# A change to a kernel

A Trainium2 kernel in Tile. Each change is traced through the code before it is run; then its result is given, and at the end why.

## The inputs

From the reference program:

~~~python
kernel_name = 'mk_gnn_resnorm_d4_gnn_r16_b4ee9a'
~~~

The reference program's inputs, by name, type and shape:

~~~text
x: float32 [6250, 128]
src: int32 [200000]
dst: int32 [200000]
edge_attr_3: float32 [200000, 3]
edge_weight1: float32 [200000, 1]
L0_gnn_t_emb: float32 [128]
L0_gnn_g1: float32 [128]
L0_gnn_bn1: float32 [128]
L0_gnn_W1: float32 [128, 128]
L0_gnn_b1: float32 [128]
L0_gnn_Wt1: float32 [128, 128]
L0_gnn_bt1: float32 [128]
L0_gnn_g2: float32 [128]
L0_gnn_bn2: float32 [128]
L0_gnn_W2: float32 [128, 128]
L0_gnn_b2: float32 [128]
L0_gnn_Wt2: float32 [128, 128]
L0_gnn_bt2: float32 [128]
L1_gnn_W: float32 [128, 128]
L1_gnn_att_src: float32 [4, 32]
L1_gnn_att_dst: float32 [4, 32]
L1_gnn_bias: float32 [128]
L2_gnn_Wq: float32 [128, 128]
L2_gnn_bq: float32 [128]
L2_gnn_Wk: float32 [128, 128]
L2_gnn_bk: float32 [128]
L2_gnn_Wv: float32 [128, 128]
L2_gnn_bv: float32 [128]
L2_gnn_We1: float32 [128, 1]
L2_gnn_be1: float32 [128]
L2_gnn_We2: float32 [8, 128]
L2_gnn_be2: float32 [8]
L2_gnn_Wo: float32 [128, 128]
L2_gnn_bo: float32 [128]
L2_gnn_ln_g: float32 [128]
L2_gnn_ln_b: float32 [128]
L3_gnn_W_msg: float32 [256, 128]
L3_gnn_b_msg: float32 [128]
L3_gnn_W_upd: float32 [256, 128]
L3_gnn_b_upd: float32 [128]
~~~

## The kernel

This version passes the check below. Parts that the changes do not touch are left out, as marked.

~~~python
import math
from contextlib import ExitStack
import concourse.bass as bass
import concourse.tile as tile
from concourse import mybir
from concourse._compat import with_exitstack
from concourse.masks import make_identity
F32 = mybir.dt.float32
I32 = mybir.dt.int32
BF16 = mybir.dt.bfloat16
AF = mybir.ActivationFunctionType
# ... lines 12 to 17 stand in the diff
P = 128
N = 6250
E = 200000
C = 128
NB = 49
NL = N - (NB - 1) * P
NK = NB + 1
T = 1568
TL = E - (P - 1) * T
G = 4
GE = G * P
NG = (P * T + NK * (GE - 1)) // GE
NC = NG * G
# ... lines 31 to 43 stand in the diff
    def pool(self, stack, name, bufs=1, space=None):
        kw = {} if space is None else {"space": space}
        return stack.enter_context(self.tc.tile_pool(name=name, bufs=bufs, **kw))
    def row(self, pool, ap, n, name):
        t = pool.tile([P, n], F32, name=name)
        self.nc.sync.dma_start(t, bass.AP(tensor=ap.tensor, offset=ap.offset, ap=[[0, P], [1, n]]))
        return t
    def col(self, pool, ap, name):
        t = pool.tile([P, 1], F32, name=name)
        self.nc.sync.dma_start(t, bass.AP(tensor=ap.tensor, offset=ap.offset, ap=[[1, P], [1, 1]]))
# ... lines 54 to 58 left out
    def weight_t(self, pool, ap, name):
        nc, n = self.nc, ap.shape[0]
        t = pool.tile([P, n], F32, name=name)
        with self.tc.tile_pool(name="wt", bufs=1) as sb, self.tc.tile_pool(name="wtp", bufs=1, space=PSUM) as ps:
# ... lines 63 to 70 left out
    def edges(self, cols, g, u):
        return cols[:, bass.ds((g + u) * G, G)]
    def block(self, table, g, u, engines=(DVE,)):
        return self.nc.values_load(
            table[0:1, bass.ds(g + u, 1)],
            engines=list(engines),
            min_val=0,
            max_val=NK - 1,
            skip_runtime_bounds_check_because="it is clamped where it is made",
# ... lines 80 to 82 left out
        st = pool.tile([P, G], I32, name=name + "_idx")
# ... lines 84 to 114 left out
        st = pool.tile([P, NB, 6], F32, name="ln_st")
# ... lines 116 to 151 left out
    def constants(self):
        nc = self.nc
        c = self.const = self.pool(self.ctx, "const")
        self.ident = c.tile([P, P], F32, name="ident")
        make_identity(nc, self.ident)
        self.iota = c.tile([P, P], F32, name="iota")
        nc.gpsimd.iota(self.iota, pattern=[[1, P]], base=0, channel_multiplier=0, allow_small_or_imprecise_dtypes=True)
        self.ones = c.tile([P, P], F32, name="ones")
        nc.vector.memset(self.ones, 1.0)
# ... lines 161 to 179 stand in the diff
        nc.gpsimd.iota(low, pattern=[[0, 1]], base=0, channel_multiplier=1)
        nc.vector.tensor_single_scalar(low, low, 15, op=ALU.bitwise_and)
        nc.vector.tensor_scalar(self.spare, low, -1.0, float(NONE - LAST), op0=ALU.mult, op1=ALU.add)
        self.any = c.tile([P, 1], F32, name="any")
        nc.vector.tensor_scalar_add(self.any, self.node, -float(LAST))
        odd = c.tile([P, 1], I32, name="odd")
        nc.gpsimd.iota(odd, pattern=[[0, 1]], base=0, channel_multiplier=1)
        nc.vector.tensor_single_scalar(odd, odd, 1, op=ALU.bitwise_and)
        self.sign = c.tile([P, 1], F32, name="sign")
        nc.vector.tensor_scalar(self.sign, odd, -2.0, 1.0, op0=ALU.mult, op1=ALU.add)
    def pcol(self):
        t = self.const.tile([P, 1], F32, name="pcol")
        self.nc.gpsimd.iota(t, pattern=[[0, 1]], base=0, channel_multiplier=1, allow_small_or_imprecise_dtypes=True)
        return t
    def given(self, pool, ap, pad, dtype, name):
        nc = self.nc
        t = pool.tile([P, T], dtype, name=name)
        nc.vector.memset(t, pad)
# ... lines 198 to 205 stand in the diff
            pool, mpool, pa, pb = with_
            n = a.shape[1] * a.shape[2] if len(a.shape) == 3 else a.shape[1]
            def like(pool, name):
                t = pool.tile([P, n], F32, name=name)
# ... lines 210 to 212 left out
            nc.scalar.copy(t, pa)
        nc.vector.tensor_tensor(out=lo, in0=a, in1=b, op=ALU.min)
        nc.vector.tensor_tensor(out=hi, in0=a, in1=b, op=ALU.max)
        if with_ is not None:
            nc.vector.copy_predicated(pa, m.bitcast(I32), pb)
            nc.vector.copy_predicated(pb, m.bitcast(I32), t)
# ... lines 219 to 229 stand in the diff
                d[:, :], d, 13, None, op0=ALU.logical_shift_left
            )
# ... lines 232 to 287 stand in the diff
            if load is not None:
                cl = sb.tile([P, M], F32, name="cl")
                wk = self.pool(st, "swk", 2)
                early = st.enter_context(ExitStack())
                mk = self.pool(early, "smk", 2, PSUM)
            def step(f, g, cols, d, l, mirror=False):
# ... lines 294 to 296 left out
                if load is not None:
                    w = [wk, mk, *self.pairs(l[:, cols], d)]
# ... lines 299 to 303 left out
            def turned(f, l, hf):
                out = []
                for a, name in ((f, "turn"), (l, "turn_l")):
                    if a is None:
                        continue
                    p = psa.tile([P, HM], F32, name=name)
                    for q in range(HB):
                        nc.tensor.transpose(
                            p[:, q * P : (q + 1) * P], a[:, hf * HM + q * P : hf * HM + (q + 1) * P], self.ident
                        )
# ... lines 314 to 324 stand in the diff
            psa = self.pool(st, "spa", 2, PSUM)
            for k in range(12, 19):
                j = k - 12
                d = 1 << j
                for hf, cols in enumerate(halves):
                    ps = turned(cur, load, hf)
                    p = ps[0]
                    o = tmp.tile([P, HM // 2], F32, name="other")
                    w = None
                    if load is not None:
                        nc.scalar.copy(cl[:, cols], ps[1])
                    if k < 18:
                        pv = p.rearrange("p (m e s d) -> p m e s d", e=2, s=2, d=d)
                        ov = o.rearrange("p (m e d) -> p m e d", e=2, d=d)
                        to = ca[:, cols].rearrange("p (m e s d) -> p m e s d", e=2, s=2, d=d)
# ... lines 340 to 373 left out
                ends = []
                for hf, cols in enumerate(halves):
# ... lines 376 to 383 left out
                    nc.scalar.copy(ov, b)
                    if load is not None:
                        nc.scalar.copy(load[:, cols], ps[1])
                    ends.append((a, ov))
                for hf, cols in enumerate(halves):
                    a, ov = ends[hf]
                    w = None if load is None else (wk, mk, *self.pairs(load[:, cols], 64))
                    self.swap(a, ov, *self.pairs(nxt[:, cols], 64), w)
                    u, v = nxt, cur
                    for q in range(5, -1, -1):
# ... lines 394 to 400 stand in the diff
        b = pool.tile([P, M], BF16, name="pl_b")
        nc.vector.tensor_single_scalar(d, k, LAST, op=ALU.bitwise_and)
        nc.vector.tensor_scalar(v, d, float(LAST), -200.0, op0=ALU.is_equal, op1=ALU.mult)
# ... lines 404 to 472 stand in the diff
        key = sc.tile([P, P * QB], F32, name="key")
        with ExitStack() as st:
            sb = self.pool(st, "so")
            zero = sb.tile([P, NB * P], F32, name="zero")
# ... lines 477 to 492 stand in the diff
                nc.gpsimd.iota(
                    pos, pattern=[[1, M]], base=0, channel_multiplier=M, allow_small_or_imprecise_dtypes=True
                )
                run = sb.tile([P, M], F32, name="run")
                cnt = sb.tile([P, M], F32, name="cnt")
                nc.vector.tensor_mul(cnt, ne[:, :M], pos)
                nc.vector.tensor_tensor_scan(run, cnt, cnt, 0.0, op0=ALU.max, op1=ALU.max)
                ps = self.pool(s2, "srp", 1, PSUM)
                pr = ps.tile([1, P], F32, name="pr")
                nc.tensor.transpose(pr, run[:, M - 1 : M], self.ident)
# ... lines 503 to 513 left out
                pt = self.pool(s2, "srt", 3, PSUM)
                keyv = key.rearrange("p (r q) -> p q r", q=QB)
                numv = num.rearrange("p (r q) -> p q r", q=QB)
                for q in range(0, QB, 4):
                    for a, to, eng in ((kx[:, 1:], keyv, "v"), (cnt, numv, "a")):
                        p = pt.tile([P, 4, P], F32, name="to_c2")
                        for k in range(4):
                            nc.tensor.transpose(p[:, k, :], a[:, (q + k) * P : (q + k + 1) * P], self.ident)
                        if eng == "v":
                            nc.vector.tensor_copy(to[:, q : q + 4, :], p)
                        else:
                            nc.scalar.activation(to[:, q : q + 4, :], p, AF.Copy, scale=-1.0)
# ... lines 526 to 543 stand in the diff
                    )
                    t2 = sb.tile([P, n], I32, name="t2")
# ... lines 546 to 560 stand in the diff
                        d = nc.gpsimd.indirect_dma_start(
                            out=cells,
                            out_offset=bass.IndirectOffsetOnAxis(ap=adr[:, q : q + 1], axis=0),
                            in_=num[:, q : q + 1],
                            in_offset=None,
# ... lines 566 to 606 stand in the diff
            ps = self.pool(st, "dgp", 1, PSUM)
            mk = self.pool(st, "dgm", 6)
            d = self.given(sb, i["dst"], PADKEY, I32, "dg_d")
            b = sb.tile([P, T], BF16, name="dg_b")
            l = sb.tile([P, T], F32, name="dg_l")
            t = sb.tile([P, T], I32, name="dg_t")
            nc.vector.tensor_single_scalar(t, d, 7, op=ALU.logical_shift_right)
            nc.vector.tensor_copy(b, t)
            nc.vector.tensor_single_scalar(t, d, P - 1, op=ALU.bitwise_and)
            nc.vector.tensor_copy(l, t)
            it = sb.tile([P, P], BF16, name="dg_i")
            nc.vector.tensor_copy(it, self.iota)
            W = T // 8
            p = ps.tile([P, NB], F32, name="dg_ps")
            for q in range(0, T, W):
                m = sb.tile([P, NB, W], BF16, name="dg_m", bufs=2)
                for k in range(NB):
                    nc.vector.tensor_scalar(m[:, k, :], b[:, q : q + W], float(k), None, op0=ALU.is_equal)
                for k in range(W):
                    oh = mk.tile([P, P], BF16, name="dg_oh")
# ... lines 627 to 633 stand in the diff
            sb = self.pool(st, "mm", 2)
            ps = self.pool(st, "mmp", 4, PSUM)
            for b in range(NB + len(stages)):
                if b < NB:
# ... lines 638 to 652 left out
        st = pool.tile([P, 6], F32, name="nm_st")
# ... lines 654 to 666 left out
        held = {}
# ... lines 668 to 677 left out
    def layer0(self, x, deg, front):
        nc, i = self.nc, self.i
        with ExitStack() as st:
# ... lines 681 to 705 left out
            with self.tc.tile_pool(name="l0n", bufs=1) as ln:
                self.layernorm(ln, x, h, gain1, bn1)
            self.dense(h, [(w1, lambda b, p: nc.vector.tensor_scalar_mul(hw[:, b, :], p, dinv[:, b : b + 1]))])
            tmp = self.pool(st, "l0t", 3)
            ps = self.pool(st, "l0q", 2, PSUM)
            def first(b, p):
# ... lines 712 to 716 left out
            def second(b, p):
# ... lines 718 to 731 left out
    def layer1_front(self, pool):
# ... lines 733 to 737 left out
        def begin(st):
            cs = self.pool(st, "l1c")
            w = self.weight(cs, i["L1_gnn_W"], "w")
            both = cs.tile([P, 2, C], F32, name="both")
# ... lines 742 to 751 left out
            tmp = cs.tile([P, 2, C], F32, name="l1_tmp")
# ... lines 753 to 770 left out
        return begin
    def layer1(self, x, deg, edges):
        nc, i = self.nc, self.i
        H, D = 4, 34
# ... lines 775 to 781 stand in the diff
            acc = sb.tile([P, NK, H * D], F32, name="acc")
            av = acc[:, :NB, :].rearrange("p b (h d) -> p b h d", d=D)
            nc.gpsimd.memset(acc, 0.0)
            acc_f = acc.rearrange("p b f -> p (b f)")
            tab_f = tab.rearrange("p b k h -> p (b k h)")
            with ExitStack() as s2:
                cs = self.pool(s2, "l1k")
                hsel = cs.tile([BH, H], F32, name="hsel")
                nc.gpsimd.iota(
                    hsel, pattern=[[1, H]], base=BH, channel_multiplier=-1, allow_small_or_imprecise_dtypes=True
                )
                hi = cs.tile([BH, H], I32, name="hi")
# ... lines 794 to 797 left out
                nc.gpsimd.iota(
                    gsel, pattern=[[-H, BG]], base=0, channel_multiplier=1, allow_small_or_imprecise_dtypes=True
# ... lines 800 to 804 left out
                with self.tc.tile_pool(name="l1s", bufs=1, space=PSUM) as ps:
# ... lines 806 to 819 left out
                def fetch(t):
# ... lines 821 to 823 left out
                    for u in range(BG):
# ... lines 825 to 838 left out
                        blk = self.block(table, g, 0)
# ... lines 840 to 844 left out
                    to = bp.tile([P, BC, 2 * H], F32, name="to")
# ... lines 846 to 851 left out
                def greatest(t, got, to):
                    nonlocal run
                    g0 = t * BG
                    fl = bp.tile([BH, GE + 1], F32, name="fl")
# ... lines 856 to 865 left out
                    sc = bp.tile([P, G, BG, H], F32, name="sc")
# ... lines 867 to 928 left out
                def sums(t, got, wt, fo):
                    for u in range(BG):
# ... lines 931 to 941 left out
                        sc = wk.tile([P, H], F32, name="scale")
                        nc.vector.tensor_scalar_add(sc, p[:, H * D :], 1.0)
                        blk = self.block(table, g, 0)
# ... lines 945 to 948 left out
                NT = NG // BG
                cur = fetch(0)
                for t in range(NT):
                    got, to = cur
                    top, old = greatest(t, got, to)
                    wt, fo = weights(t, got, to, top, old)
                    if t + 1 < NT:
                        cur = fetch(t + 1)
                    sums(t, got, wt, fo)
            with ExitStack() as s2:
                cs = self.pool(s2, "l1e")
                bias = self.row(cs, i["L1_gnn_bias"], C, "bias")
# ... lines 961 to 971 left out
                for b in range(NB):
                    hv = h[:, b, :].rearrange("p (h d) -> p h d", h=H)
                    shape = [P, H, F]
                    nc.vector.tensor_mul(
                        hv,
                        hr[:, b, :].rearrange("p (h d) -> p h d", d=D)[:, :, :F],
                        own[:, b, :].unsqueeze(2).to_broadcast(shape),
                    )
                    nc.vector.tensor_add(hv, hv, av[:, b, :, :F])
                    nc.vector.tensor_mul(hv, hv, r[:, b, :].unsqueeze(2).to_broadcast(shape))
                nc.vector.tensor_add(h, h, bias[:, None, :].to_broadcast([P, NB, C]))
# ... lines 983 to 985 left out
    def layer2(self, x, edges):
        nc, i = self.nc, self.i
        H, D = 8, C // 8
        W = H * (D + 1)
# ... lines 990 to 996 stand in the diff
            rows = dram.tile([NB * P, R], F32, name="kv_rows")
            NT = NG // BG
            w1 = self.col(sb, i["L2_gnn_We1"], "w1")
# ... lines 1000 to 1017 left out
            begin = sb.tile([NT, 2], I32, name="begin")
# ... lines 1019 to 1062 left out
            def load(g0):
# ... lines 1064 to 1109 left out
                pb = pb1.tile([P, GE], F32, name="pb")
# ... lines 1111 to 1193 left out
            bf = wk.tile([NT, 2], F32, name="bf")
# ... lines 1195 to 1211 left out
            pr = pb1.tile([P, GE], F32, name="pb")
# ... lines 1213 to 1223 left out
        with self.tc.tile_pool(name="cut", bufs=1) as sb:
# ... lines 1225 to 1239 left out
    def layer2_end(self, x, acc, scale, H, D):
        nc, i = self.nc, self.i
        shape = [P, NB, C]
        with ExitStack() as s2:
# ... lines 1244 to 1262 left out
            def add(b, p):
# ... lines 1264 to 1266 left out
            with self.tc.tile_pool(name="l2n", bufs=1) as ln:
# ... lines 1268 to 1270 left out
    def layer3(self, x, deg):
        nc, i = self.nc, self.i
        with ExitStack() as st:
# ... lines 1274 to 1278 left out
            both = sb.tile([P, 2 * C], F32, name="w_both")
# ... lines 1280 to 1292 left out
            tmp = self.pool(st, "l3t", 3)
            ps = self.pool(st, "l3q", 2, PSUM)
            full = {}
            def end(b, p):
                v = full[b] = tmp.tile([P, C], F32, name="full", bufs=4)
# ... lines 1298 to 1307 left out
            self.product(y, end, self.projection(tmp, ps, x, both, take))
    def run(self, layers=4):
        nc, i = self.nc, self.i
        x = self.const.tile([P, NB, C], F32, name="x")
        nc.vector.memset(x[:, NB - 1, :], 0.0)
        full = (NB - 1) * P
        nc.sync.dma_start(x[:, : NB - 1, :], i["x"][:full, :].rearrange("(b p) f -> p b f", p=P))
        nc.sync.dma_start(x[:NL, NB - 1, :], i["x"][full:, :])
        self.rows = self.pool(self.ctx, "rows", 1, DRAM).tile([NB * P, C], F32, name="rows")
        oc = self.pool(self.ctx, "out")
        dram = self.pool(self.ctx, "edges", 1, DRAM)
        with ExitStack() as held:
# ... lines 1320 to 1328 stand in the diff
                self.layer1(x, deg, into)
        if layers > 2:
            self.layer2(x, outof)
        if layers > 3:
            self.layer3(x, deg)
# ... lines 1334 to 1358 left out
~~~

## The check

Each version is built for the chip and then run in the instruction-level simulator with its race detector on. The run must end, and the outputs must be finite and agree with the reference within bounds. A version can fail by a data race, a semaphore race, a deadlock, NaN or inf, wrong values, a read of memory that it has not written, or a refusal by the build. The simulator fills memory that was never written with NaN and refuses most reads of bytes that still belong to an earlier tile. Tile gives a tile its slot at its first write; tiles of one tag take their slots in the order in which the code first writes them, while other ready work may be reordered; a deadlock over slots is found when the kernel is built. The race detector takes semaphore waits and drains, with what follows from them, as order. Queue order serves between TensorE's matmuls and transposes, except in the row-tile case below; on another engine it does not order a compute instruction's write after an earlier compute instruction's read, whatever the distance. It also counts as data races, when nothing orders them, two engines on one PSUM bank and 32-partition quadrant, reads included; two matmuls from different row tiles of one tiling mode into one bank and quadrant; and two Pool instructions in which different Q7 cores both read or both write the same 16 partitions, the cores being counted from each operand's start partition. A wait on an engine's compute instruction covers its earlier compute instructions. Most reads of SBUF or PSUM bytes last written under another tensor's name are refused, padding included.

## Change 1, to the kernel above

~~~diff
--- before.py
+++ after.py
@@ -12,6 +12,7 @@
 ALU = mybir.AluOpType
 AX = mybir.AxisListType
 DVE = mybir.EngineType.DVE
+SP = mybir.EngineType.SP
 ACT = mybir.EngineType.Activation
 PSUM = bass.MemoryType.PSUM
 DRAM = bass.MemoryType.DRAM
@@ -31,13 +32,14 @@
 U = 9
 M = 2048
 QB = M // P
+NS = (E + P - 1) // P
 KEYBIT = 0x40000000
 LAST = 8191
 NONE = NB * P - 1
 PADKEY = NB * P + P - 1
 PADLOC = -73.0
 BIG = 1e30
-assert NL + 16 <= P and NG % U == 0 and T + NB * G <= M and NC <= P * QB
+assert NL + 16 <= P and NG % U == 0 and NC <= P * QB and T <= M
 class Gnn:
     def __init__(self, ctx, tc, ins, out):
         self.ctx, self.tc, self.nc, self.i, self.out = ctx, tc, tc.nc, ins, out
@@ -161,19 +163,20 @@
         self.before = c.tile([P, P], F32, name="before")
         self.node = self.pcol()
         nc.vector.tensor_scalar(self.before, self.iota, self.node, None, op0=ALU.is_gt)
-        self.place = c.tile([P, NB, G], F32, name="place")
-        nc.gpsimd.iota(
-            self.place, pattern=[[0, NB], [P, G]], base=0, channel_multiplier=1, allow_small_or_imprecise_dtypes=True
-        )
-        self.fill = c.tile([P, NB, G], I32, name="fill")
-        nc.gpsimd.iota(self.fill, pattern=[[1, NB], [0, G]], base=0, channel_multiplier=0)
+        self.begins = c.tile([P, NB], F32, name="begins")
+        nc.gpsimd.iota(self.begins.bitcast(I32), pattern=[[1, NB]], base=0, channel_multiplier=0)
         nc.vector.tensor_scalar(
-            self.fill,
-            self.fill,
+            self.begins.bitcast(I32),
+            self.begins.bitcast(I32),
             20,
-            KEYBIT | (P - 1) << 13 | LAST,
+            KEYBIT | (1 << 20) - 1,
             op0=ALU.logical_shift_left,
             op1=ALU.bitwise_or,
+        )
+        nc.vector.tensor_scalar_mul(self.begins, self.begins, -1.0)
+        self.groups4 = c.tile([P, 4 * P], F32, name="groups4")
+        nc.gpsimd.iota(
+            self.groups4, pattern=[[1, 4 * P]], base=0, channel_multiplier=0, allow_small_or_imprecise_dtypes=True
         )
         self.spare = c.tile([P, 1], F32, name="spare")
         low = c.tile([P, 1], I32, name="low4")
@@ -198,8 +201,6 @@
         nc.sync.dma_start(t[: P - 1, :], ap[: (P - 1) * T].rearrange("(p t) -> p t", t=T))
         nc.sync.dma_start(t[P - 1 : P, :TL], ap[(P - 1) * T :].rearrange("(p t) -> p t", p=1))
         return t
-    def groups(self):
-        return self.tc.For_i(0, NG, U)
     def swap(self, a, b, lo, hi, with_=None):
         nc = self.nc
         if with_ is not None:
@@ -219,11 +220,11 @@
     def pairs(self, ap, d):
         v = ap.rearrange("p (m two d) -> p m two d", two=2, d=d)
         return v[:, :, 0, :], v[:, :, 1, :]
-    def keys(self, sb, ps, first, second, beside):
+    def keys(self, sb, first, second):
         nc, i = self.nc, self.i
         k = sb.tile([P, M], F32, name="k0")
         ki = k.bitcast(I32)
-        with self.tc.tile_pool(name="ks", bufs=1) as tmp, self.tc.tile_pool(name="km", bufs=3) as mk:
+        with self.tc.tile_pool(name="ks", bufs=1) as tmp:
             d = self.given(tmp, i[first], LAST, I32, "kd")
             s = self.given(tmp, i[second], LAST, I32, "ksrc")
             nc.vector.tensor_scalar(
@@ -232,56 +233,101 @@
             nc.vector.tensor_tensor(out=s, in0=s, in1=d, op=ALU.bitwise_or)
             nc.vector.tensor_single_scalar(ki[:, :T], s, KEYBIT, op=ALU.bitwise_or)
             nc.vector.memset(ki[:, T:], KEYBIT | LAST << 13 | LAST)
-            nc.vector.tensor_single_scalar(d, d, 20, op=ALU.logical_shift_right)
-            bf = tmp.tile([P, T], BF16, name="kb")
-            nc.vector.tensor_copy(bf, d)
-            if beside:
-                w = P
-                cs = tmp.tile([P, NB], F32, name="kcs")
-                for b in range(0, NB, 7):
-                    m = mk.tile([P, 7, T], BF16, name="kmask7", bufs=1)
-                    for q in range(7):
-                        nc.vector.tensor_scalar(m[:, q, :], bf, float(b + q), None, op0=ALU.is_equal)
-                    nc.vector.tensor_reduce(out=cs[:, b : b + 7], in_=m, axis=AX.X, op=ALU.add)
-            else:
-                one = tmp.tile([P, 1], BF16, name="kone")
-                nc.vector.memset(one, 1.0)
-                w = T // 14
-                cp = ps.tile([w, NB], F32, name="kcp")
-                for b in range(NB):
-                    m = mk.tile([P, T], BF16, name="kmask")
-                    nc.vector.tensor_scalar(m, bf, float(b), None, op0=ALU.is_equal)
-                    for q in range(14):
-                        nc.tensor.matmul(
-                            cp[:, b : b + 1], m[:, q * w : (q + 1) * w], one, start=q == 0, stop=q == 13
-                        )
-                cs = tmp.tile([w, NB], F32, name="kcs")
-                nc.vector.tensor_copy(cs, cp)
-            tp = ps.tile([P, NB], F32, name="ktp")
-            nc.tensor.matmul(tp, self.ones[:w, :], cs, start=True, stop=True)
-            r = tmp.tile([P, NB], I32, name="kr")
-            nc.vector.tensor_scalar(r, tp, -1.0, float(1 << 20), op0=ALU.mult, op1=ALU.add)
-            nc.vector.tensor_single_scalar(r, r, GE - 1, op=ALU.bitwise_and)
-            rf = tmp.tile([P, NB], F32, name="krf")
-            nc.vector.tensor_copy(rf, r)
-            need = tmp.tile([P, NB, G], F32, name="kneed")
-            nc.vector.tensor_tensor(
-                out=need, in0=self.place, in1=rf.unsqueeze(2).to_broadcast([P, NB, G]), op=ALU.is_lt
+        return k
+    def counts(self, pool, k):
+        nc = self.nc
+        c = pool.tile([P, NK], F32, name="counts")
+        nc.vector.memset(c[:, 0:1], float(M))
+        with self.tc.tile_pool(name="ct", bufs=1) as tmp:
+            junk = tmp.tile([P, M], BF16, name="ct_sign")
+            for b in range(NB):
+                nc.scalar.activation(
+                    junk, k, AF.Sign, bias=self.begins[:, b : b + 1], accum_out=c[:, b + 1 : b + 2]
+                )
+        return c
+    def plan(self, pool, c, table):
+        nc = self.nc
+        begin = pool.tile([1, 4 * P], I32, name="pn_begin")
+        blk = pool.tile([P, M // GE], F32, name="pn_blk")
+        fill = pool.tile([P, M // GE], I32, name="pn_fill")
+        with ExitStack() as st:
+            tmp = self.pool(st, "pn")
+            ps = self.pool(st, "pnp", 1, PSUM)
+            both = tmp.tile([P, NB], F32, name="pn_both")
+            nc.vector.tensor_sub(both, c[:, :NB], c[:, 1:])
+            pl = ps.tile([NB, 2], F32, name="pn_len")
+            nc.tensor.matmul(pl[:, 0:1], both, self.ones[:, 0:1], start=True, stop=True)
+            n = tmp.tile([NB, 1], I32, name="pn_n")
+            nc.vector.tensor_scalar(n, pl[:, 0:1], 0.5, float(GE - 1), op0=ALU.mult, op1=ALU.add)
+            nc.vector.tensor_single_scalar(n, n, GE.bit_length() - 1, op=ALU.logical_shift_right)
+            nf = tmp.tile([NB, 1], F32, name="pn_nf")
+            nc.vector.tensor_copy(nf, n)
+            w = tmp.tile([NB, 2], F32, name="pn_w")
+            nc.vector.memset(w[:, 0:1], 1.0)
+            ln = tmp.tile([NB, 1], F32, name="pn_ln")
+            nc.vector.tensor_scalar_mul(ln, pl[:, 0:1], 0.5)
+            nc.vector.scalar_tensor_tensor(w[:, 1:2], nf, -float(GE), ln, op0=ALU.mult, op1=ALU.add)
+            nc.tensor.matmul(pl[:, 1:2], self.before[:NB, :NB], nf, start=True, stop=False)
+            nc.tensor.matmul(pl[:, 1:2], self.ident[:NB, :NB], nf, start=False, stop=True)
+            e = tmp.tile([NB, 1], F32, name="pn_e")
+            nc.vector.tensor_copy(e, pl[:, 1:2])
+            m = tmp.tile([NB, 4 * P], F32, name="pn_m")
+            nc.vector.tensor_scalar(m, self.groups4[:NB, :], e, None, op0=ALU.is_ge)
+            pb = ps.tile([1, 4 * P], F32, name="pn_pb")
+            nc.tensor.matmul(pb, w[:, 0:1], m, start=True, stop=True)
+            nc.vector.tensor_copy(table, pb)
+            po = ps.tile([1, 4 * P], F32, name="pn_po")
+            nc.tensor.matmul(po, w[:, 1:2], m, start=True, stop=True)
+            nc.vector.scalar_tensor_tensor(
+                begin, self.groups4[0:1, :], float(GE), po, op0=ALU.mult, op1=ALU.add
             )
-            nc.vector.copy_predicated(
-                ki[:, T : T + NB * G],
-                need.rearrange("p b g -> p (b g)").bitcast(I32),
-                self.fill.rearrange("p b g -> p (b g)"),
+            pp = ps.tile([P, M // GE], F32, name="pn_pp")
+            k = M // GE
+            for q in range(k):
+                nc.tensor.matmul(pp[:, q : q + 1], m[:, q :: k], w[:, 0:1], start=True, stop=True)
+            nc.vector.tensor_copy(blk, pp)
+            nc.vector.tensor_copy(fill, pp)
+            nc.vector.tensor_scalar(
+                fill,
+                fill,
+                20,
+                KEYBIT | (P - 1) << 13 | LAST,
+                op0=ALU.logical_shift_left,
+                op1=ALU.bitwise_or,
             )
-        return k
-    def sort(self, sb, out, first, second, load=None):
+        return begin, blk, fill
+    def spread(self, begin, flat, to):
+        nc = self.nc
+        k = M // GE
+        for g in range(NG):
+            r = nc.values_load(
+                begin[0:1, g : g + 1],
+                engines=[SP],
+                min_val=0,
+                max_val=P * M - GE,
+                skip_runtime_bounds_check_because="no group begins later than if all before it were full",
+            )
+            nc.sync.dma_start(
+                to[g // k : g // k + 1, :, g % k * GE : (g % k + 1) * GE],
+                flat[:, bass.ds(r, GE)].unsqueeze(0),
+            )
+    def filled(self, k, blk, fill):
+        nc = self.nc
+        q = M // GE
+        with self.tc.tile_pool(name="fl", bufs=2) as pool:
+            for u in range(q):
+                part = k[:, u * GE : (u + 1) * GE]
+                b = pool.tile([P, GE], I32, name="fl_b")
+                off = pool.tile([P, GE], F32, name="fl_off")
+                nc.vector.tensor_scalar(b, part, 20, 63, op0=ALU.logical_shift_right, op1=ALU.bitwise_and)
+                nc.vector.tensor_scalar(off, b, blk[:, u : u + 1], None, op0=ALU.not_equal)
+                nc.vector.copy_predicated(part, off.bitcast(I32), fill[:, u : u + 1].to_broadcast([P, GE]))
+    def sort(self, sb, out, cur, load=None):
         nc = self.nc
         HM, HB = M // 2, QB // 2
         halves = [slice(hf * HM, (hf + 1) * HM) for hf in range(2)]
         with ExitStack() as st:
-            with self.tc.tile_pool(name="kps", bufs=1, space=PSUM) as ps:
-                cur = self.keys(sb, ps, first, second, load is not None)
-            nxt = sb.tile([P, M], F32, name="k1")
+            given, nxt = cur, sb.tile([P, M], F32, name="k1")
             ca = sb.tile([P, M], F32, name="ca")
             cb = sb.tile([P, M], F32, name="cb")
             tmp = self.pool(st, "stm", 2)
@@ -314,11 +360,13 @@
                     out.append(p)
                 return out
             nc.vector.tensor_scalar(nxt, cur, self.sign, None, op0=ALU.mult)
-            cur, nxt = nxt, cur
+            cur, nxt = nxt, ca
             for k in range(1, 12):
                 for q in range(k - 1, -1, -1):
                     step(cur, nxt, slice(0, M), 1 << q, load, q == k - 1)
                     cur, nxt = nxt, cur
+            assert nxt is ca
+            nxt = given
             if load is not None:
                 early.close()
                 mk = wk
@@ -394,7 +442,10 @@
                         step(u, out if k == 18 and q == 0 else v, cols, 1 << q, load)
                         u, v = v, u
                 cur, nxt = u, v
-    def places(self, pool, k, to):
+    def places(self, k, to):
+        with self.tc.tile_pool(name="pl", bufs=1) as pool:
+            self.places_in(pool, k, to)
+    def places_in(self, pool, k, to):
         nc = self.nc
         d = pool.tile([P, M], I32, name="pl_d")
         v = pool.tile([P, M], F32, name="pl_v")
@@ -404,69 +455,126 @@
         nc.vector.tensor_scalar(d, k, 13, P - 1, op0=ALU.logical_shift_right, op1=ALU.bitwise_and)
         nc.vector.tensor_add(b, v, d)
         nc.scalar.dma_start(to.rearrange("(p k) e -> p (k e)", p=P), b)
-    def group_blocks(self, pool, k, table):
-        nc = self.nc
-        tg = pool.tile([P, M // GE], I32, name="tg")
-        nc.vector.tensor_scalar(tg, k[:, :M:GE], 20, 63, op0=ALU.logical_shift_right, op1=ALU.bitwise_and)
-        nc.vector.tensor_scalar_min(tg, tg, float(NK - 1))
-        nc.scalar.dma_start(table, tg)
-    def outgoing(self, c, dram):
+    def ordered(self, ic, oc, st, dram, deg):
         nc, i = self.nc, self.i
-        table = c.tile([1, 4 * P], I32, name="out_table")
+        flat1 = dram.tile([1, P * M], F32, name="in_flat")
+        flat2 = dram.tile([2, P * M], F32, name="out_flat")
+        pp = self.pool(st, "plan")
+        table1 = ic.tile([1, 4 * P], I32, name="in_table")
+        table2 = oc.tile([1, 4 * P], I32, name="out_table")
+        cnt = self.adjacency(st, flat1, pp)
+        with ExitStack() as s2:
+            kp = self.pool(s2, "kp").tile([P, 1, M + 1], F32, name="kp")
+            nc.vector.memset(kp.bitcast(I32), KEYBIT | LAST << 13 | LAST)
+            begin1, blk1, fill1 = self.plan(pp, cnt, table1)
+            self.spread(begin1, flat1, kp[:, :, 1:])
+            so = self.pool(s2, "os")
+            k = so.tile([P, M], F32, name="ok")
+            l = so.tile([P, M], F32, name="ol")
+            nc.vector.memset(l[:, :], 0.0)
+            e = i["edge_weight1"].rearrange("e o -> (e o)")
+            nc.scalar.dma_start(l[: P - 1, :T], e[: (P - 1) * T].rearrange("(p t) -> p t", t=T))
+            nc.scalar.dma_start(l[P - 1 : P, :TL], e[(P - 1) * T :].rearrange("(p t) -> p t", p=1))
+            with self.tc.tile_pool(name="og0", bufs=1) as sb:
+                k0 = self.keys(sb, "src", "dst")
+                cnt = self.counts(pp, k0)
+                self.degrees(deg)
+                begin2, blk2, fill2 = self.plan(pp, cnt, table2)
+                with self.tc.tile_pool(name="ogs", bufs=1) as sb:
+                    self.sort(sb, k, k0, l)
+            nc.scalar.dma_start(flat2[0, :].rearrange("(p t) -> p t", p=P), k)
+            nc.scalar.dma_start(flat2[1, :].rearrange("(p t) -> p t", p=P), l)
+            into = self.incoming(ic, dram, kp[:, 0, :], blk1, fill1)
+            kl = self.pool(s2, "kl").tile([P, 2, M], F32, name="kl")
+            nc.vector.memset(kl.bitcast(I32), KEYBIT | LAST << 13 | LAST)
+            self.spread(begin2, flat2, kl)
+            outof = self.outgoing(oc, dram, kl, blk2, fill2)
+        return (table1, *into), (table2, *outof)
+    def by_chunk(self, ps, k, to):
+        nc = self.nc
+        v = to.rearrange("p (r q) -> p q r", q=QB)
+        for q in range(0, QB, 4):
+            p = ps.tile([P, 4, P], F32, name="bc_ps")
+            for j in range(4):
+                nc.tensor.transpose(p[:, j, :], k[:, (q + j) * P : (q + j + 1) * P], self.ident)
+            nc.scalar.copy(v[:, q : q + 4, :], p)
+    def named(self, ps, k, loc, idx, row):
+        nc = self.nc
+        with self.tc.tile_pool(name="nm", bufs=1) as pool:
+            t = pool.tile([P, P * QB], F32, name="nm_k")
+            self.by_chunk(ps, k, t)
+            s = pool.tile([P, NC], I32, name="nm_s")
+            inv = pool.tile([P, NC], F32, name="nm_inv")
+            kk = t.bitcast(I32)[:, :NC]
+            nc.vector.tensor_single_scalar(s, kk, LAST, op=ALU.bitwise_and)
+            nc.vector.tensor_scalar(inv, s, float(LAST), None, op0=ALU.is_equal)
+            nc.vector.scalar_tensor_tensor(idx, inv, row, s, op0=ALU.mult, op1=ALU.add)
+            nc.vector.tensor_scalar(s, kk, 13, P - 1, op0=ALU.logical_shift_right, op1=ALU.bitwise_and)
+            nc.vector.scalar_tensor_tensor(loc, inv, -200.0, s, op0=ALU.mult, op1=ALU.add)
+    def outgoing(self, c, dram, kl, blk, fill):
+        nc = self.nc
         loc = c.tile([P, NC], F32, name="out_loc")
         idx = c.tile([P, NC], I32, name="out_idx")
         length = c.tile([P, NC], F32, name="out_len")
         lengths = dram.tile([M * P // GE, GE], F32, name="out_lengths")
         place = dram.tile([M * P // GE, GE], BF16, name="out_place")
-        with ExitStack() as st:
-            sb = self.pool(st, "og")
-            k = sb.tile([P, M], F32, name="ok")
-            l = sb.tile([P, M], F32, name="ol")
-            nc.vector.memset(l[:, :], 0.0)
-            e = i["edge_weight1"].rearrange("e o -> (e o)")
-            nc.scalar.dma_start(l[: P - 1, :T], e[: (P - 1) * T].rearrange("(p t) -> p t", t=T))
-            nc.scalar.dma_start(l[P - 1 : P, :TL], e[(P - 1) * T :].rearrange("(p t) -> p t", p=1))
-            with self.tc.tile_pool(name="ogs", bufs=1) as so:
-                self.sort(so, k, "src", "dst", l)
-            sb = self.pool(st, "oge")
-            self.group_blocks(sb, k.bitcast(I32), table)
+        k, l = kl[:, 0, :], kl[:, 1, :]
+        with self.tc.tile_pool(name="oge", bufs=1) as sb, self.tc.tile_pool(name="ogp", bufs=2, space=PSUM) as ps:
+            self.filled(k.bitcast(I32), blk, fill)
             nc.scalar.dma_start(lengths.rearrange("(p k) e -> p (k e)", p=P), l)
-            self.places(sb, k.bitcast(I32), place)
-            ps = self.pool(st, "ogp", 2, PSUM)
-            kt = sb.tile([P, P * QB], I32, name="okt")
-            lt = sb.tile([P, P * QB], F32, name="olt")
-            keyv = kt.rearrange("p (r q) -> p q r", q=QB)
-            lenv = lt.rearrange("p (r q) -> p q r", q=QB)
+            self.places(k.bitcast(I32), place)
+            self.named(ps, k, loc, idx, self.any)
+            t = sb.tile([P, P * QB], F32, name="ot")
+            self.by_chunk(ps, l, t)
+            nc.vector.tensor_copy(length, t[:, :NC])
+        return loc, idx, length, lengths, place
+    def incoming(self, c, dram, kp, blk, fill):
+        nc = self.nc
+        loc = c.tile([P, NC], F32, name="in_loc")
+        idx = c.tile([P, NC], I32, name="in_idx")
+        first = c.tile([P, P * QB], F32, name="in_first")
+        flags = dram.tile([1 << 18], F32, name="in_flags")
+        same = dram.tile([1 << 18], F32, name="in_same")
+        place = dram.tile([M * P // GE, GE], BF16, name="in_place")
+        ends = dram.tile([2, M * P // GE], F32, name="in_ends")
+        with self.tc.tile_pool(name="ex", bufs=1) as sb, self.tc.tile_pool(name="exp", bufs=2, space=PSUM) as ps:
+            ki = kp.bitcast(I32)
+            self.filled(ki[:, 1:], blk, fill)
+            nc.vector.memset(kp[:, 0:1], 0.0)
+            nc.scalar.dma_start(kp[1:P, 0:1], kp[: P - 1, M : M + 1])
+            self.places(ki[:, 1:], place)
+            self.named(ps, kp[:, 1:], loc, idx, self.spare)
+            dk = sb.tile([P, M + 1], I32, name="dk")
+            nc.vector.tensor_single_scalar(dk, ki, 13, op=ALU.logical_shift_right)
+            new = sb.tile([P, M], F32, name="new")
+            nc.vector.tensor_tensor(out=new, in0=dk[:, 1:], in1=dk[:, :M], op=ALU.not_equal)
+            nc.vector.tensor_scalar_mul(new, new, -BIG)
+            rst = sb.tile([P, M], F32, name="rst")
+            nc.vector.memset(rst, 0.0)
+            nc.vector.memset(rst[:, ::GE], BIG)
+            cum = sb.tile([P, M], F32, name="cum")
+            nc.vector.tensor_tensor_scan(cum, rst, new, 0.0, op0=ALU.add, op1=ALU.min)
+            nc.scalar.dma_start(flags.rearrange("(p t) -> p t", p=P), new)
+            nc.scalar.dma_start(same.rearrange("(p t) -> p t", p=P), cum)
+            with nc.allow_non_contiguous_dma(reason="a thousand words, once"):
+                nc.scalar.dma_start(ends[0, :].rearrange("(p k) -> p k", p=P), cum[:, GE - 1 :: GE])
+                nc.scalar.dma_start(ends[1, :].rearrange("(p k) -> p k", p=P), new[:, ::GE])
+            low = sb.tile([P, 1], F32, name="low")
+            nc.vector.memset(low, -BIG)
+            fv = first.rearrange("p (r q) -> p q r", q=QB)
             for q in range(0, QB, 4):
-                for a, to in ((k, keyv), (l, lenv)):
-                    p = ps.tile([P, 4, P], F32, name="og_ps")
-                    for j in range(4):
-                        nc.tensor.transpose(p[:, j, :], a[:, (q + j) * P : (q + j + 1) * P], self.ident)
-                    if a is k:
-                        nc.vector.tensor_copy(to[:, q : q + 4, :], p.bitcast(I32))
-                    else:
-                        nc.scalar.copy(to[:, q : q + 4, :], p)
-            nc.scalar.copy(length, lt[:, :NC])
-            s = sb.tile([P, NC], I32, name="os")
-            inv = sb.tile([P, NC], F32, name="oinv")
-            kk = kt[:, :NC]
-            nc.vector.tensor_single_scalar(s, kk, LAST, op=ALU.bitwise_and)
-            nc.vector.tensor_scalar(inv, s, float(LAST), None, op0=ALU.is_equal)
-            nc.vector.scalar_tensor_tensor(idx, inv, self.any, s, op0=ALU.mult, op1=ALU.add)
-            nc.vector.tensor_scalar(s, kk, 13, P - 1, op0=ALU.logical_shift_right, op1=ALU.bitwise_and)
-            nc.vector.scalar_tensor_tensor(loc, inv, -200.0, s, op0=ALU.mult, op1=ALU.add)
-        return table, (loc, idx, length, lengths, place)
-    def adjacency(self, c, hold, dram):
+                p = ps.tile([P, 4, P], F32, name="ex_ps")
+                for k in range(4):
+                    nc.tensor.transpose(p[:, k, :], new[:, (q + k) * P : (q + k + 1) * P], self.ident)
+                nc.scalar.activation(fv[:, q : q + 4, :], p, AF.Identity, scale=-1.0, bias=low)
+        return loc, idx, first, flags, same, place, ends
+    def adjacency(self, hold, flat, counted):
         nc, tc = self.nc, self.tc
         self.adj = self.pool(self.ctx, "adj", 1, DRAM).tile([NB, P, 64 * P], F32, name="adj")
         cells = self.adj.rearrange("b s (k o) -> (b s k) o", o=1)
-        table = c.tile([1, 4 * P], I32, name="in_table")
-        loc = c.tile([P, NC], F32, name="in_loc")
-        idx = c.tile([P, NC], I32, name="in_idx")
-        CR = NC // QB + 1
         sc = self.pool(hold, "sc")
         num = sc.tile([P, P * QB], F32, name="num")
-        adr = sc.tile([P, NC], I32, name="adr")
+        adr = sc.tile([P, NS], I32, name="adr")
         top = ExitStack()
         sc = self.pool(top, "sk")
         kx = sc.tile([P, M + 2], F32, name="kx")
@@ -477,16 +585,17 @@
             nc.gpsimd.memset(zero, 0.0)
             with ExitStack() as s2:
                 with tc.tile_pool(name="srt", bufs=1) as so:
-                    self.sort(so, kx[:, 1 : M + 1], "dst", "src")
+                    k0 = self.keys(so, "dst", "src")
+                    cnts = self.counts(counted, k0)
+                    self.sort(so, kx[:, 1 : M + 1], k0)
                 for b in range(NB):
                     nc.sync.dma_start(self.adj[b, :, : NB * P], zero)
                 nc.vector.memset(kx[:, 0:1], 0.0)
                 nc.vector.memset(kx[:, M + 1 : M + 2], 0.0)
                 nc.scalar.dma_start(kx[1:P, 0:1], kx[: P - 1, M : M + 1])
                 nc.scalar.dma_start(kx[: P - 1, M + 1 : M + 2], kx[1:P, 1:2])
-                ki = kx.bitcast(I32)
+                nc.scalar.dma_start(flat[0, :].rearrange("(p t) -> p t", p=P), kx[:, 1 : M + 1])
                 sb = self.pool(s2, "sq")
-                self.group_blocks(sb, ki[:, 1 : M + 1], table)
                 ne = sb.tile([P, M + 1], F32, name="ne")
                 nc.vector.tensor_tensor(out=ne, in0=kx[:, 1:], in1=kx[:, : M + 1], op=ALU.not_equal)
                 pos = sb.tile([P, M], F32, name="pos")
@@ -526,18 +635,15 @@
             with ExitStack() as s2:
                 sb = self.pool(s2, "sa", 2)
                 one = self.pool(s2, "sa1")
-                hole = one.tile([P, NC], I32, name="hole")
-                nc.gpsimd.iota(hole, pattern=[[1, NC]], base=NB * P, channel_multiplier=64 * P)
+                hole = one.tile([P, NS], I32, name="hole")
+                nc.gpsimd.iota(hole, pattern=[[1, NS]], base=NB * P, channel_multiplier=64 * P)
                 kk = key.bitcast(I32)
-                for r0, r1 in ((0, 14), (14, 50), (50, CR)):
-                    c0, c1 = r0 * QB, min(NC, r1 * QB)
+                for r0, r1 in ((0, 14), (14, 50), (50, P)):
+                    c0, c1 = r0 * QB, min(NS, r1 * QB)
                     n = c1 - c0
                     k = kk[:, c0:c1]
                     s = sb.tile([P, n], I32, name="s")
                     nc.vector.tensor_single_scalar(s, k, LAST, op=ALU.bitwise_and)
-                    inv = sb.tile([P, n], F32, name="inv")
-                    nc.vector.tensor_scalar(inv, s, float(LAST), None, op0=ALU.is_equal)
-                    nc.vector.scalar_tensor_tensor(idx[:, c0:c1], inv, self.spare, s, op0=ALU.mult, op1=ALU.add)
                     t1 = sb.tile([P, n], I32, name="t1")
                     nc.vector.tensor_scalar(
                         t1, k, P - 1, 13, op0=ALU.bitwise_and, op1=ALU.logical_shift_left
@@ -546,15 +652,15 @@
                     nc.vector.tensor_scalar(
                         t2, k, 13, P - 1, op0=ALU.logical_shift_right, op1=ALU.bitwise_and
                     )
-                    nc.vector.scalar_tensor_tensor(loc[:, c0:c1], inv, -200.0, t2, op0=ALU.mult, op1=ALU.add)
                     nc.vector.scalar_tensor_tensor(
                         t1, k, 63 << 20 | 63 << 7, t1, op0=ALU.bitwise_and, op1=ALU.bitwise_or
                     )
                     a = adr[:, c0:c1]
                     nc.vector.tensor_tensor(out=a, in0=t1, in1=t2, op=ALU.bitwise_or)
                     off = sb.tile([P, n], F32, name="off")
+                    nc.vector.tensor_scalar(off, s, float(LAST), None, op0=ALU.is_equal)
                     nc.vector.scalar_tensor_tensor(
-                        off, num[:, c0:c1], 0.0, inv, op0=ALU.is_equal, op1=ALU.max
+                        off, num[:, c0:c1], 0.0, off, op0=ALU.is_equal, op1=ALU.max
                     )
                     nc.vector.copy_predicated(a, off.bitcast(I32), hole[:, c0:c1])
                     for q in range(c0, c1):
@@ -566,41 +672,10 @@
                         )
                         tc.declare_no_dep(d.ins, group="adj", reason="each pair has a place of its own")
                         tc.add_to_no_dep_group("adj", d.ins)
-        first = c.tile([P, P * QB], F32, name="in_first")
-        flags = dram.tile([1 << 18], F32, name="in_flags")
-        same = dram.tile([1 << 18], F32, name="in_same")
-        place = dram.tile([M * P // GE, GE], BF16, name="in_place")
-        ends = dram.tile([2, M * P // GE], F32, name="in_ends")
-        with tc.tile_pool(name="ex", bufs=1) as sb, tc.tile_pool(name="exp", bufs=2, space=PSUM) as ps:
-            dk = sb.tile([P, M + 1], I32, name="dk")
-            nc.vector.tensor_single_scalar(dk, ki[:, : M + 1], 13, op=ALU.logical_shift_right)
-            new = sb.tile([P, M], F32, name="new")
-            nc.vector.tensor_tensor(out=new, in0=dk[:, 1:], in1=dk[:, :M], op=ALU.not_equal)
-            nc.vector.tensor_scalar_mul(new, new, -BIG)
-            rst = sb.tile([P, M], F32, name="rst")
-            nc.vector.memset(rst, 0.0)
-            nc.vector.memset(rst[:, ::GE], BIG)
-            cum = sb.tile([P, M], F32, name="cum")
-            nc.vector.tensor_tensor_scan(cum, rst, new, 0.0, op0=ALU.add, op1=ALU.min)
-            nc.scalar.dma_start(flags.rearrange("(p t) -> p t", p=P), new)
-            nc.scalar.dma_start(same.rearrange("(p t) -> p t", p=P), cum)
-            with nc.allow_non_contiguous_dma(reason="a thousand words, once"):
-                nc.scalar.dma_start(ends[0, :].rearrange("(p k) -> p k", p=P), cum[:, GE - 1 :: GE])
-                nc.scalar.dma_start(ends[1, :].rearrange("(p k) -> p k", p=P), new[:, ::GE])
-            self.places(sb, ki[:, 1 : M + 1], place)
-            low = sb.tile([P, 1], F32, name="low")
-            nc.vector.memset(low, -BIG)
-            fv = first.rearrange("p (r q) -> p q r", q=QB)
-            for q in range(0, QB, 4):
-                p = ps.tile([P, 4, P], F32, name="ex_ps")
-                for k in range(4):
-                    nc.tensor.transpose(p[:, k, :], new[:, (q + k) * P : (q + k + 1) * P], self.ident)
-                nc.scalar.activation(fv[:, q : q + 4, :], p, AF.Identity, scale=-1.0, bias=low)
         top.close()
-        return table, (loc, idx, first, flags, same, place, ends)
-    def degrees(self):
+        return cnts
+    def degrees(self, deg):
         nc, i = self.nc, self.i
-        deg = self.const.tile([P, NK], F32, name="deg")
         nc.vector.memset(deg, 0.0)
         with ExitStack() as st:
             sb = self.pool(st, "dg")
@@ -627,7 +702,6 @@
                     nc.vector.tensor_scalar(oh, it, l[:, q + k : q + k + 1], None, op0=ALU.is_equal)
                     nc.tensor.matmul(p, oh, m[:, :, k], start=q + k == 0, stop=q + k == T - 1)
             nc.vector.tensor_copy(deg[:, :NB], p)
-        return deg
     def product(self, rows, end, stages=()):
         nc = self.nc
         with ExitStack() as st:
@@ -775,7 +849,7 @@
         F = D - 2
         BG = 9
         BC, BH = BG * G, BG * H
-        table, (loc, idx, first, flags, same, place, ends) = edges
+        table, loc, idx, first, flags, same, place, ends = edges
         with ExitStack() as st:
             sb = self.pool(st, "l1")
             rows, tab = self.gat_rows, self.gat_tab
@@ -990,7 +1064,7 @@
         R = C + W
         BG = 7
         BC = BG * G
-        table, (loc, idx, length, lengths, places) = edges
+        table, loc, idx, length, lengths, places = edges
         with ExitStack() as st:
             sb = self.pool(st, "l2")
             dram = self.pool(st, "l2d", 1, DRAM)
@@ -1320,9 +1394,8 @@
             ic = self.pool(held, "in")
             front = self.layer1_front(ic)
             with ExitStack() as st:
-                into = self.adjacency(ic, st, dram)
-                outof = self.outgoing(oc, dram)
-                deg = self.degrees()
+                deg = self.const.tile([P, NK], F32, name="deg")
+                into, outof = self.ordered(ic, oc, st, dram, deg)
                 if layers > 0:
                     self.layer0(x, deg, front)
             if layers > 1:
~~~

### Trace

1. Hunks in order.
- Imports and constants: `SP`; NS = 200127//128 = 1563; the assert loses its `T + NB * G` term.
- `constants`: `place` and `fill` go; `begins` [P,49] and `groups4` [P,512] come.
- `groups()` goes. `keys` loses its counting and its PSUM pool.
- New: `counts`, `plan`, `spread`, `filled`. `plan` puts `pn_begin`, `pn_blk`, `pn_fill` in the caller's pool, and scratch in pools `pn` and `pnp`.
- `sort` takes `cur`; its first phase ping-pongs k1 with `ca`.
- `places` gets its own pool; `group_blocks` goes; `ordered`, `by_chunk`, `named`, `outgoing`, `incoming` are new or rewritten.
- `adjacency` writes `flat` and handles NS columns; `degrees` takes `deg`; layers 1 and 2 unpack flat tuples; `run` calls `ordered`.

2. `begins`. The iota gives b, shifted by 20 and ORed with 0x400FFFFF, so b=0 gives 0x400FFFFF and b=48 gives 0x430FFFFF. Read as floats these are positive and monotone; the multiply by -1.0 makes the bias. Does a key ever equal the bound? That needs source 8191, while real sources stay below 6250 and padding sits in block 63. So Sign is +1 or -1, and `accum_out` into F32 gives (above minus below). With `c[:, 0:1]` = 2048, `c[b] - c[b+1]` is twice the length of block b. The count closes.

3. `plan` arithmetic. `both` against ones gives 2·len on 49 partitions. n = (len+511)>>9, with GE.bit_length()-1 = 9. `before` is j>p, so `before` plus `ident` gives inclusive ends; the second matmul has start=False and adds to the column just written. The start=True on column 1 clears bits in the bank and not the data of column 0, as the Trainium skill says of PSUM. m = g>=e; pb counts finished blocks, at most 49 = NK-1. begin = 512g + Σ(len-512·nf): the first group begins at 0, later ones at the true edge offset, past the last at E plus whole groups. At g=440 this is at most 225280, below 261632. pp for q takes groups 4p+q, matching [P,4]. Each of pb, po is 2048 bytes, one bank. Values close.

4. `spread`. NG = 226254//512 = 441. g=0 writes partition 0 columns 0..511; g=220 writes partition 55 columns 0..511; g=440 writes partition 110 columns 0..511. The remainder holds the memset pattern, and both views have shapes [1,1,512] or [1,2,512] on both sides. Nothing unwritten is read.

5. `sort`. The steps for k=1..11 number 66, an even count, so `nxt is ca` holds and `cur` is k1. Then `nxt = given`, as the later phase needs `ca` for `to`. The assert passes.

6. `adjacency`. `kx[:, 1:M+1]` is the sort's output before the flat DMA. The third chunk runs from 800 to 1563, within `key`, and `adr` has 1563 columns. `off` in place is elementwise. This closes.

7. Tags in pool `plan`. `pp = self.pool(st, "plan")` has bufs=1. Which tiles live across the second call? Call one: `begin1, blk1, fill1 = self.plan(pp, cnt, table1)`. Call two: `begin2, blk2, fill2 = self.plan(pp, cnt, table2)`, on the same pool, with the same names and the same variable names, so each tag has one slot.
- `counts`: the first tile's last reader is plan 1's `tensor_sub`, before the second `counts`. It closes.
- `pn_begin`: the last reader of begin1 is `self.spread(begin1, ...)`, before plan 2. It closes.
- `pn_blk` and `pn_fill`: the readers of blk1 and fill1 are in `self.incoming(ic, dram, kp[:, 0, :], blk1, fill1)`, through `self.filled(ki[:, 1:], blk, fill)`, which the code places after plan 2 and after the second sort.

8. Can the reorder save it? Plan 2's `nc.vector.tensor_copy(blk, pp)` is the first write of the second `pn_blk` tile, so it must wait until the first tile is released, that is until `filled` in `incoming` has run its four `off` compares. The question is whether those can run before plan 2's copy.
- `filled` needs `fl_b` and `fl_off`. Pool `fl` is opened after `og0` and `ogs` close, on top of `ex`, whose four M-wide tiles (dk, new, rst, cum) take about 32 KiB. That base is where `og0` began. `og0` and `ogs` held k0, k1, ca, cb, cl of 8 KiB each, 40 KiB, plus `tmp` and `swk`. So the `fl` bytes lie over tiles of the second sort and wait for that sort.
- The second sort, with load, opens `psa = self.pool(st, "spa", 2, PSUM)` with tags `turn` and `turn_l`, each [P,1024] F32 = 4 KiB = 2 banks; 2 tags × 2 bufs × 2 banks = all 8 banks.
- Plan 2's `pn_pp` occupies one of those 8 banks, and it is released only after both `tensor_copy(blk, pp)` and `tensor_copy(fill, pp)`.

9. The circle: the copy into `pn_blk` waits for `filled` on blk1; `filled` waits for the sort's SBUF; the sort waits for the bank of `pn_pp`; that bank waits for the copy. `pn_fill` makes the same circle. No choice of ready work breaks it, since each edge is a slot or space dependency.

10. Remaining places. `kp[:, 0:1]` is memset before the shift DMA, and `named` and `by_chunk` write all 2048 columns before NC=1764 are read. `kl` lengths at filled slots are finite values of other edges; their use in layer 2 is in lines left out. The SBUF total cannot be formed, since `layer1_front` and others are partly left out; `kp` adds 8 KiB during the second sort.

11. Weighing. Arithmetic and coverage close; a space refusal stays only possible. The single-slot `pn_blk` and `pn_fill`, rewritten while their first tiles still await a later reader, tie into a cycle on every schedule. The forecast is a slot deadlock, reported when the kernel is built.

Verdict before the run: it deadlocks (chance of passing: 5 in 100).

### Result

The version deadlocked.

~~~text
DeadlockException: Deadlock detected!
Tile pn_blk_13008 (needed by I-13047, InstTensorCopy from kernel.py::288) is waiting for a slot of tag 'pn_blk' (without tag= or offset=, a tile's tag is its name) of pool 'plan' (bufs=1); all of that tag's slots are held by pn_blk_5983.
If the tiles on a line above must be live at the same time, raise bufs= for their tag or give some of them another tag.
  line 1428, in kernel: with tile.TileContext(nc) as tc:
~~~

## Trying a fix

Steps 7 to 9 found this fault: `pn_blk_13008` is plan 2's tile, its InstTensorCopy is `nc.vector.tensor_copy(blk, pp)`, and `pn_blk_5983` is `blk1`, still awaiting `filled`. `pn_blk` and `pn_fill` each need a second slot; `counts` and `pn_begin` have their last readers before plan 2.

~~~diff
--- before.py
+++ after.py
@@ -249,6 +249,6 @@
         nc = self.nc
         begin = pool.tile([1, 4 * P], I32, name="pn_begin")
-        blk = pool.tile([P, M // GE], F32, name="pn_blk")
-        fill = pool.tile([P, M // GE], I32, name="pn_fill")
+        blk = pool.tile([P, M // GE], F32, name="pn_blk", bufs=2)
+        fill = pool.tile([P, M // GE], I32, name="pn_fill", bufs=2)
         with ExitStack() as st:
             tmp = self.pool(st, "pn")
~~~

`plan` is called twice, so two slots let both calls' `blk` and `fill` live together; the copies out of `pn_pp` no longer wait for `filled`, its bank is freed and the second sort can start. The added space is two four-word tiles per partition. What remains is a fault that the deadlock hid: the simulator has not yet run `spread`, and the lengths in filled slots meet left-out lines of layer 2. Chance of passing: 77 in 100.

The patched version passed the check.

The pass shows that a second slot each for `pn_blk` and `pn_fill` removes the deadlock, and that the forecast's doubts about `spread` and the layer 2 lengths do not fail this check; the patched version was not run on a chip. The patch cures the fault and gives up only a few words of SBUF per partition. No run tested the `pn_fill` hunk alone. `bufs=2` on the whole pool would give these two tags the same second slots, and spare ones to `counts` and `pn_begin`, at 2 KiB per partition for `pn_begin` alone.

## Why change 1 failed

The slot rule decides, together with the circle of step 9: a tile takes its slot at its first write, as the check's text says, and a tag with one slot gives it to a second tile only after the first tile's last reader, which here itself waits for the second tile's write.

Before the change no such tile outlived a second call. `keys` made `need` in its own scratch pool and used it there, before the sort, and the fill pattern was a constant. The change moved the filling behind both plans.

On a chip. The build stops while the instructions are being ordered, so no program exists and nothing reaches a chip.

The trace in hindsight. Steps 7 to 9 decided it: one slot, a later reader of blk1, and a first write by plan 2. The result settles the reuse of `pn_blk`; it does not print the circle of step 9. The SBUF half of step 8, that `fl` lies over the second sort's tiles, supposes how pools are laid out, which no printed line states; the 8-bank count of `spa` does follow from the code. The message does not name the `pn_fill` circle. The space and layer 2 length doubts of step 10 are settled by the patched version, which built and gave accepted values. Step 10 is wrong that the lengths at filled slots are all values of other edges: past the last edge they are the 0.0 of the padding, and in the slots that `spread` never writes they are the memset pattern read as a float; all of these are finite.

To carry over. When a helper that names its own tiles is called a second time on the same bufs=1 pool, check for each returned tile whether its last reader stands before the second call's first write; if it stands later, check what that reader waits for.
